# A change to a kernel

A Trainium2 kernel in Tile for eight cores. Each change is traced through the code before it is run; then its result is given, and at the end why.

## The inputs

From the reference program:

~~~python
kernel_name = 'mk_conv_preact_d1_conv_nhwc64_5c4015'
_drawn_inputs = setup_float32
def setup_float32(seed: int = 0):
    np.random.seed(seed)
    _w = jnp.asarray
    def _rec_inputs():
        import jax
        import jax.numpy as jnp
        _gk = jax.random.key(0)
        x = -0.0004039 + 1 * jax.random.normal(jax.random.fold_in(_gk, 1), (1, 512, 384, 64), jnp.float32)
        return x
    x = _rec_inputs()
    def _L0_conv_setup():
        import jax, jax.numpy as jnp
        import numpy as np
        INF = 1000000000.0
        EPS = 1e-05
        def layer_norm(x, g, b):
            mu = jnp.mean(x, axis=-1, keepdims=True)
            var = jnp.mean(jnp.square(x - mu), axis=-1, keepdims=True)
            return (x - mu) * jax.lax.rsqrt(var + EPS) * g + b
        key = jax.random.key(0)
        ks = jax.random.split(key, 12)
        B, S, N = (1, 512, 384)
        c_in, c_hid, c_z, H = (64, 32, 128, 8)
        d = c_hid * H
        sc = lambda fan: 1.0 / np.sqrt(fan)
        return {'m': jax.random.normal(ks[0], (B, S, N, c_in), jnp.float32), 'z': jax.random.normal(ks[1], (B, N, N, c_z), jnp.float32), 'mask': jnp.ones((B, N, N), jnp.float32), 'gamma_m': jnp.ones((c_in,), jnp.float32), 'beta_m': jnp.zeros((c_in,), jnp.float32), 'gamma_z': jnp.ones((c_z,), jnp.float32), 'beta_z': jnp.zeros((c_z,), jnp.float32), 'w_z': jax.random.normal(ks[2], (c_z, H), jnp.float32) * sc(c_z), 'b_z': jnp.zeros((H,), jnp.float32), 'w_v': jax.random.normal(ks[3], (c_in, d), jnp.float32) * sc(c_in), 'b_v': jnp.zeros((d,), jnp.float32), 'w_g': jax.random.normal(ks[4], (c_in, d), jnp.float32) * sc(c_in), 'b_g': jnp.zeros((d,), jnp.float32), 'w_o': jax.random.normal(ks[5], (d, c_in), jnp.float32) * sc(d), 'b_o': jnp.zeros((c_in,), jnp.float32)}
    _L0_conv_all = _L0_conv_setup()
    _L0_conv_in = {k: v for k, v in _L0_conv_all.items() if k in ('z', 'mask', 'gamma_m', 'beta_m', 'gamma_z', 'beta_z', 'w_z', 'b_z', 'w_v', 'b_v', 'w_g', 'b_g', 'w_o', 'b_o', )}
    del _L0_conv_all
    return {
        "x": x,
        "L0_conv_z": _L0_conv_in["z"],
        "L0_conv_mask": _L0_conv_in["mask"],
        "L0_conv_gamma_m": _L0_conv_in["gamma_m"],
        "L0_conv_beta_m": _L0_conv_in["beta_m"],
        "L0_conv_gamma_z": _L0_conv_in["gamma_z"],
        "L0_conv_beta_z": _L0_conv_in["beta_z"],
        "L0_conv_w_z": _L0_conv_in["w_z"],
        "L0_conv_b_z": _L0_conv_in["b_z"],
        "L0_conv_w_v": _L0_conv_in["w_v"],
        "L0_conv_b_v": _L0_conv_in["b_v"],
        "L0_conv_w_g": _L0_conv_in["w_g"],
        "L0_conv_b_g": _L0_conv_in["b_g"],
        "L0_conv_w_o": _L0_conv_in["w_o"],
        "L0_conv_b_o": _L0_conv_in["b_o"],
    }
def setup_float32(seed=0):
    import zlib
    import numpy as np
    out = dict(_drawn_inputs(seed))
    spreads = {'L0_conv_gamma_m': (1.0, 0.6),
     'L0_conv_beta_m': (0.0, 0.1),
     'L0_conv_gamma_z': (1.0, 0.6),
     'L0_conv_beta_z': (0.0, 2.0),
     'L0_conv_b_z': (0.0, 2.0),
     'L0_conv_b_v': (0.0, 0.1),
     'L0_conv_b_g': (0.0, 2.0),
     'L0_conv_b_o': (0.0, 0.1)}
    factors = {}
    for name, (base, spread) in spreads.items():
        noise = np.random.default_rng([zlib.crc32(name.encode()), seed]).standard_normal(out[name].shape)
        drawn = base * np.exp(spread * noise) if base else spread * noise
        out[name] = jnp.asarray(drawn.astype(out[name].dtype))
    for name, factor in factors.items():
        out[name] = (out[name] * factor).astype(out[name].dtype)
    return out
def setup_inputs():
    return {k: jnp.asarray(v).astype(jnp.bfloat16) for k, v in setup_float32(0).items()}
~~~

## The kernel

This version passes the check below.

~~~python
from contextlib import ExitStack
import ml_dtypes
import numpy as np
from concourse import mybir
from concourse.libnrt import ArmIdentity
from concourse.replica_groups import get_dma_mask_from_physical
BF = mybir.dt.bfloat16
F32 = mybir.dt.float32
I32 = mybir.dt.int32
ET = mybir.EngineType
AF = mybir.ActivationFunctionType
OP = mybir.AluOpType
AX = mybir.AxisListType
S = 64
N = 384
NQ = 48
H = 8
CHUNKS = [4] * 13 + [2] * 6
VBUFS = 6
LOOKAHEAD = 2
EARLY = 2
NOSYNC = mybir.DependencyInfo(mybir.DependencyClass.NoSync, mybir.DependencyReason.DATA)
def input_shard_spec():
    c = ("core_a", "core_b", "hbm")
    return {
        "x": (None, c, None, None),
        "L0_conv_z": (None, c, None, None),
        "L0_conv_mask": (None, c, None),
    }
class Plan:
    LAT = 0.15
    def __init__(self, rings):
        self.ops, self.rings = [], {r: (n, []) for r, n in rings.items()}
    def op(self, prio, engs, fn, deps=(), takes=None, at=0.0):
        o = {"prio": prio, "engs": engs, "fn": fn, "deps": list(deps), "takes": takes, "users": [], "end": None, "at": at, "n": len(self.ops)}
        self.ops.append(o)
        return o
    def use(self, holder, *ops):
        holder["users"] += ops
    def run(self, tune=()):
        for n, p, e in tune:
            o = self.ops[n]
            o["prio"] = p
            if e:
                o["engs"] = {e: o["engs"][e]}
        free, todo, order = {}, list(self.ops), []
        while todo:
            cand = []
            for o in todo:
                if any(d["end"] is None for d in o["deps"]):
                    continue
                t = max([o["at"]] + [d["end"] + (0.0 if "PE" in o["engs"] and "PE" in d["engs"] else self.LAT) for d in o["deps"]])
                if o["takes"]:
                    n, held = self.rings[o["takes"]]
                    if len(held) >= n:
                        old = held[-n]
                        if any(u["end"] is None for u in old["users"]):
                            continue
                        t = max([t] + [u["end"] + self.LAT for u in old["users"]])
                e, d = min(o["engs"].items(), key=lambda ed: max(t, free.get(ed[0], 0.0)) + ed[1])
                cand.append((max(t, free.get(e, 0.0)), o, e, d))
            assert cand, "no operation can start"
            t0 = min(c[0] for c in cand)
            e0 = min((c for c in cand if c[0] <= t0 + 1e-9), key=lambda c: c[1]["prio"])[2]
            t, o, e, d = min((c for c in cand if c[2] == e0 and c[0] <= t0 + 0.1), key=lambda c: (c[1]["prio"], c[1]["n"]))
            o["end"] = free[e] = t + d
            if o["takes"]:
                self.rings[o["takes"]][1].append(o)
            todo.remove(o)
            order.append((t, len(order), o, e))
        for t, _, o, e in sorted(order, key=lambda r: r[:2]):
            o["fn"](e)
TUNE = ()
def _arm_of_logical():
    return {a.logical: a for a in (ArmIdentity(k, n=128) for k in range(128))}
def kernel(tc, ins, outs):
    nc = tc.nc
    out = outs[0]
    x = ins["x"]
    z = ins["L0_conv_z"]
    mask = ins["L0_conv_mask"]
    arms = _arm_of_logical()
    P64 = np.eye(64) - 1.0 / 64
    P128 = np.eye(128) - 1.0 / 128
    idx = np.arange(128)
    grp = ((idx[:, None] % 64) // 2 == (idx[None, :] % 64) // 2) / 32.0
    pbd = np.kron(np.eye(2), P64)
    pdup = np.concatenate([np.concatenate([P64, P64], 1)] * 2, 0)
    cf = np.concatenate([P128, grp, pbd, pdup], 1).astype(np.float32)
    hot = np.zeros((128, 2, 32))
    for par in range(2):
        for uh in range(2):
            hot[64 * uh:64 * uh + 64, par, 2 * par + uh] = 1.0 / 64
    onesz = np.zeros((128, 4, 32))
    for s_ in range(4):
        onesz[:, s_, 8 * s_:8 * s_ + 8] = 1.0 / 128
    spread = np.zeros((128, 2, 2, 128))
    for hf in range(2):
        for mi2 in range(2):
            for uh in range(2):
                for par in range(2):
                    spread[64 * hf + 32 * mi2 + 2 * par + uh, mi2, uh, 64 * par:64 * par + 64] = 1.0
    cb = np.concatenate([a.reshape(128, -1) for a in (hot, onesz, spread)], 1).astype(ml_dtypes.bfloat16)
    cf_t = nc.inline_tensor(cf, name="tab_f32")
    cb_t = nc.inline_tensor(cb, name="tab_bf16")
    with ExitStack() as st:
        cp = st.enter_context(tc.sbuf_pool(name="consts", bufs=1))
        big = st.enter_context(tc.sbuf_pool(name="big", bufs=1))
        vp = st.enter_context(tc.sbuf_pool(name="vp", bufs=VBUFS))
        lp = st.enter_context(tc.sbuf_pool(name="lp", bufs=2))
        gp = st.enter_context(tc.sbuf_pool(name="gp", bufs=2))
        psB = st.enter_context(tc.psum_pool(name="psB", bufs=2))
        ps0 = ExitStack()
        psC = ps0.enter_context(tc.psum_pool(name="psC", bufs=3))
        psM = ps0.enter_context(tc.psum_pool(name="psM", bufs=1))
        def bank(name, dt=F32, w=512):
            return psM.tile([128, w], dt, tag="m1", name=name)
        def accbank(name):
            return psC.tile([128, 512], F32, tag="acc", name=name)
        def bank2(name, dt=F32, w=512):
            return psB.tile([128, 2, w], dt, tag="b2", name=name)
        def vtile(name):
            return vp.tile([128, 3072], BF, tag="v", name=name)
        def col(name):
            return ins["L0_conv_" + name][:].rearrange("(p o) -> p o", o=1)
        nc.scalar.preload_act_table_set("natural_log_exp_and_others")
        identt = cp.tile([128, 128], BF, name="ident")
        nc.gpsimd.memset(identt[:], 0.0)
        nc.gpsimd.affine_select(out=identt[:], in_=identt[:], compare_op=OP.not_equal, fill=1.0, base=0,
                                pattern=[[-1, 128]], channel_multiplier=1)
        ident = identt[:]
        XC = 8
        xa = []
        for i in range(S // XC):
            t = big.tile([96, XC * 256], BF, tag=f"xa{i}", name="xa")
            nc.sync.dma_start(out=t[:].rearrange("p (s f) -> p s f", s=XC),
                              in_=x[0, i * XC:(i + 1) * XC].rearrange("s (p j) c -> p s (j c)", j=4))
            xa.append(t[:].rearrange("p (s j c) -> p s j c", s=XC, j=4))
        vecs = cp.tile([128, 9], BF, name="vecs")
        wz = cp.tile([128, 8], BF, name="wz")
        wvg = cp.tile([64, 512], BF, name="wvg")
        wo = cp.tile([128, 2, 64], BF, name="wo")
        bo = cp.tile([128, 64], BF, name="bo")
        mk = cp.tile([128, 3, N], BF, name="mk")
        cfs = cp.tile([128, 512], F32, name="cfs")
        cbs = cp.tile([128, cb.shape[1]], BF, name="cbs")
        nc.sync.dma_start(out=wz[:], in_=ins["L0_conv_w_z"][:, :])
        nc.sync.dma_start(out=cfs[:], in_=cf_t[:, :])
        nc.sync.dma_start(out=cbs[:], in_=cb_t[:, :])
        nc.sync.dma_start(out=wvg[:, 0:256], in_=ins["L0_conv_w_v"][:, :])
        nc.sync.dma_start(out=wvg[:, 256:512], in_=ins["L0_conv_w_g"][:, :])
        nc.gpsimd.dma_start(out=vecs[:, 2:3], in_=col("gamma_z"))
        nc.gpsimd.dma_start(out=vecs[0:64, 0:1], in_=col("gamma_m"))
        nc.gpsimd.dma_start(out=vecs[0:64, 1:2], in_=col("beta_m"))
        nc.gpsimd.dma_start(out=vecs[:, 3:4], in_=col("beta_z"))
        nc.gpsimd.dma_start(out=vecs[:, 8:9], in_=ins["L0_conv_b_z"][:].rearrange("(o h e) -> o h e", o=1, e=1).to_broadcast([16, 8, 1]))
        nc.gpsimd.dma_start(out=vecs[:, 4:6], in_=ins["L0_conv_b_v"][:].rearrange("(g p) -> p g", g=2))
        nc.gpsimd.dma_start(out=vecs[:, 6:8], in_=ins["L0_conv_b_g"][:].rearrange("(g p) -> p g", g=2))
        p128 = cfs[:, 0:128]
        grpm = cfs[:, 128:256]
        pbdm = cfs[:, 256:384]
        pdupm = cfs[:, 384:512]
        hots = cbs[:, 0:64].rearrange("p (s m) -> p s m", s=2)
        onesz_s = cbs[:, 64:192].rearrange("p (s m) -> p s m", s=4)
        spreads = cbs[:, 192:704].rearrange("p (a u m) -> p a u m", a=2, u=2)
        stats_all = cp.tile([128, 8, 2], F32, name="stats_all")
        w_all = big.tile([128, 3, 8, 3, H, 16], BF, name="w_all")
        stag = [nc.dram_tensor(f"stag{i}", [8, sc, 128, 192], BF, kind="Internal") for i, sc in enumerate(CHUNKS)]
        cc = st.enter_context(tc.collective(
            replica_groups=[list(range(8))],
            shared_outs=[stats_all[:]] + [w_all[:, g_] for g_ in range(3)] + [t[:] for t in stag],
            sems=4 + len(CHUNKS)))
        zts = [vtile("zt") for _ in range(6)]
        def zload(c8):
            nc.sync.dma_start(out=zts[c8][:].rearrange("p (q f) -> p q f", q=8),
                              in_=z[0, c8 * 8:c8 * 8 + 8].rearrange("q (p j) c -> p q (j c)", j=3))
        for c8 in range(3):
            zload(c8)
        for g_ in range(3):
            for t_ in range(4):
                nc.sync.dma_start(out=mk[32 * t_:32 * t_ + 32, g_, :],
                                  in_=mask[0, 16 * g_:16 * g_ + 16, :].rearrange("(s t o) k -> t s o k", t=4, o=1)[t_].to_broadcast([4, 8, N]))
        st.enter_context(tc.manual_schedule(engines={ET.PE, ET.Activation, ET.DVE, ET.Pool}))
        eps = cp.tile([128, 1], F32, name="eps")
        nc.vector.memset(eps[:], 1e-5)
        vf = cp.tile([128, 9], F32, name="vf")
        gwz = cp.tile([128, 8], F32, name="gwz")
        wzp = cp.tile([128, 4, 32], BF, name="wzp")
        nc.gpsimd.memset(wzp[:], 0.0)
        wzr = cp.tile([128, 16, 8], BF, name="wzr")
        bz = cp.tile([128, 1], F32, name="bz")
        mt = cp.tile([128, 3, N], F32, name="mt")
        gwm = cp.tile([64, 512], F32, name="gwm")
        wc = cp.tile([128, 512], F32, name="wc")
        b0 = cp.tile([128, 4], F32, name="b0")
        def setup_pool(e):
            nc.gpsimd.tensor_copy(out=vf[:, 2:3], in_=vecs[:, 2:3])
            nc.gpsimd.tensor_copy(out=vf[0:64, 0:1], in_=vecs[0:64, 0:1])
            nc.gpsimd.tensor_scalar(out=gwz[:], in0=wz[:], scalar1=vf[:, 2:3], scalar2=None, op0=OP.mult)
            nc.gpsimd.tensor_scalar(out=gwm[:], in0=wvg[:], scalar1=vf[0:64, 0:1], scalar2=None, op0=OP.mult)
            nc.gpsimd.tensor_copy(out=wzr[:], in_=wz[:].rearrange("p (o h) -> p o h", o=1).to_broadcast([128, 16, 8]))
        tl = {}
        def setup_pe(e):
            ps = tl["ps"] = bank("psmall")
            nc.tensor.matmul(ps[:, 0:8], p128, gwz[:], start=True, stop=True)
            nc.tensor.matmul(ps[:, 8:9], wzr[:].rearrange("p t h -> p (t h)"), vecs[:, 3:4], start=True, stop=True)
            for b_ in range(4):
                nc.tensor.matmul(ps[:, 16 + b_:17 + b_], wvg[:, 128 * b_:128 * b_ + 128], vecs[0:64, 1:2], start=True, stop=True)
        def setup_evac(e):
            ps = tl["ps"]
            for s_ in range(4):
                nc.vector.tensor_copy(out=wzp[:, s_, 8 * s_:8 * s_ + 8], in_=ps[:, 0:8])
            nc.vector.tensor_tensor(out=bz[:], in0=ps[:, 8:9], in1=vecs[:, 8:9], op=OP.add)
            nc.vector.tensor_tensor(out=b0[:], in0=ps[:, 16:20], in1=vecs[:, 4:8], op=OP.add)
        def setup_wc(e):
            tl["pwc"] = bank("pwc")
            nc.tensor.matmul(tl["pwc"][:, :], pdupm[0:64, :], gwm[:], start=True, stop=True)
        def setup_wc2(e):
            nc.scalar.copy(out=wc[:], in_=tl["pwc"][:])
        def setup_mask(g_):
            def f(e):
                nc.gpsimd.tensor_scalar(out=mt[:, g_, :], in0=mk[:, g_, :], scalar1=-1.0, scalar2=1e9, op0=OP.add, op1=OP.mult)
            return f
        xT = big.tile([128, 32, N], BF, name="xT")
        bst = cp.tile([128, 28, 6], F32, name="bst")
        acc = cp.tile([128, 2, 4], F32, name="acc")
        nbn = 0
        warm = accbank("warm")
        junk = cp.tile([128, N], BF, name="junk")
        def xtrans(u4):
            def f(e):
                pt = tl["xt", u4] = bank2("xt", BF, 1024)
                for uu in range(4):
                    for j in range(4):
                        for par in range(2):
                            o_ = (uu % 2) * 384 + j * 96
                            nc.tensor.transpose(pt[64 * par:64 * par + 64, uu // 2, o_:o_ + 96], xa[u4][:, 2 * uu + par, j, :], ident[0:96, 0:96])
                if u4 < 7:
                    nc.tensor.matmul(warm[:, 0:512], ident[0:96, :], xa[u4][:, 0:2, :, :].rearrange("p s j c -> p (s j c)"), start=True, stop=True)
            return f
        def xevac(u4):
            def f(e):
                pt, u0 = tl["xt", u4], u4 * 4
                nc.scalar.copy(out=xT[:, u0:u0 + 2, :].rearrange("p u (n j) -> p u j n", j=4),
                               in_=pt[:, 0, 0:768].rearrange("p (u j n) -> p u j n", u=2, j=4))
                nc.scalar.copy(out=xT[:, u0 + 2, :].rearrange("p (n j) -> p j n", j=4),
                               in_=pt[:, 1, 0:384].rearrange("p (j n) -> p j n", j=4))
                dst = xT[:, u0 + 3, :].rearrange("p (n j) -> p j n", j=4)
                src = pt[:, 1, 384:768].rearrange("p (j n) -> p j n", j=4)
                if u4 % 2:
                    nc.scalar.activation(out=dst, in_=src, func=AF.Copy, accum_out=acc[:, 0, u4 // 2:u4 // 2 + 1])
                    nc.scalar.activation(out=junk[:], in_=pt[:, 1, 384:768], func=AF.Square, accum_out=acc[:, 1, u4 // 2:u4 // 2 + 1])
                else:
                    nc.scalar.copy(out=dst, in_=src)
            return f
        def xstat(u4):
            def f(e):
                for uu in range(4 - u4 % 2):
                    nc.vector.bn_stats(out=bst[:, 4 * u4 - u4 // 2 + uu, :], in_=xT[:, u4 * 4 + uu, :])
            return f
        mv = cp.tile([128, 4], F32, name="mv")
        mine = cp.tile([128, 2], F32, name="mine")
        def xmine(e):
            nc.vector.bn_aggr(out=mv[:, 0:2], in_=bst[:].rearrange("p a b -> p (a b)"))
            nc.vector.scalar_tensor_tensor(out=mv[:, 1:2], in0=mv[:, 0:1], scalar=mv[:, 0:1], in1=mv[:, 1:2], op0=OP.mult, op1=OP.add)
            nc.vector.tensor_reduce(out=mv[:, 2:4], in_=acc[:], axis=AX.X, op=OP.add)
            nc.vector.tensor_scalar(out=mv[:, 2:4], in0=mv[:, 2:4], scalar1=1.0 / (32 * N), scalar2=None, op0=OP.mult)
            nc.vector.scalar_tensor_tensor(out=mine[:], in0=mv[:, 0:2], scalar=28.0 / 32, in1=mv[:, 2:4], op0=OP.mult, op1=OP.add)
        def xsend(e):
            i1 = cc.remote_dma_broadcast_einops(stats_all[:], mine[:], remote_sem=cc.sems[0], repeat="R p f -> S p R f")
            cc.wait_inc(cc.sems[0], i1, acquire=[stats_all[:]])
            for c8 in range(3, 6):
                nc.gpsimd.tensor_copy(out=zts[c8][0:1, 0:1], in_=mine[0:1, 0:1])
                zload(c8)
            nc.gpsimd.dma_start(out=wo[:], in_=ins["L0_conv_w_o"][:, :].rearrange("(g p) c -> p g c", g=2))
            nc.gpsimd.dma_start(out=bo[:], in_=ins["L0_conv_b_o"][:].rearrange("(o c) -> o c", o=1).to_broadcast([128, 64]))
        ssum = cp.tile([128, 2], F32, name="ssum")
        gst = cp.tile([128, 6], F32, name="gst")
        gsd = cp.tile([128, 1], F32, name="gsd")
        w1 = cp.tile([128, 64], BF, name="w1")
        bvec = cp.tile([128, 1], F32, name="bvec")
        weff = cp.tile([128, 512], BF, name="weff")
        negm, rgn = gst[:, 2:3], gst[:, 4:5]
        def gn1(e):
            nc.vector.tensor_reduce(out=ssum[:], in_=stats_all[:].rearrange("p r f -> p f r"), axis=AX.X, op=OP.add)
        def gn2(e):
            pg = tl["pg"] = bank("pg")
            nc.tensor.matmul(pg[:, 0:2], grpm, ssum[:], start=True, stop=True)
        def gn3(e):
            nc.vector.tensor_copy(out=gst[:, 0:2], in_=tl["pg"][:, 0:2])
            nc.vector.tensor_scalar(out=gst[:, 2:3], in0=gst[:, 0:1], scalar1=-1.0, scalar2=None, op0=OP.mult)
            nc.vector.scalar_tensor_tensor(out=gst[:, 3:4], in0=gst[:, 2:3], scalar=gst[:, 0:1], in1=gst[:, 1:2], op0=OP.mult, op1=OP.add)
        def gn4(e):
            nc.scalar.activation(out=gsd[:], in_=gst[:, 3:4], func=AF.Ln, bias=eps[:])
            nc.scalar.activation(out=gst[:, 4:5], in_=gsd[:], func=AF.Exp, scale=-0.5)
        def gn5(e):
            nc.vector.tensor_tensor(out=gst[:, 5:6], in0=gst[:, 2:3], in1=gst[:, 4:5], op=OP.mult)
            nc.vector.tensor_scalar(out=w1[:], in0=pdupm[:, 0:64], scalar1=rgn, scalar2=None, op0=OP.mult)
        def gn6(e):
            pbs = tl["pbs"] = bank("pbs")
            nc.tensor.matmul(pbs[:, 0:1], pbdm, gst[:, 5:6], start=True, stop=True)
        def gn7(e):
            nc.vector.tensor_copy(out=bvec[:], in_=tl["pbs"][:, 0:1])
        def gn8(e):
            nc.vector.tensor_scalar(out=weff[:], in0=wc[:], scalar1=rgn, scalar2=None, op0=OP.mult)
        vq = {}
        rstds = [lp.tile([128, N], BF, tag=f"rstd{mg}", bufs=1, name="rstd") for mg in range(4)]
        def ln_xc(m):
            def f(e):
                xc = tl["xc", m] = bank2("xc")
                for uh in range(2):
                    for par in range(2):
                        nc.tensor.matmul(xc[64 * uh:64 * uh + 64, par, 0:N], w1[64 * par:64 * par + 64, :],
                                         xT[64 * par:64 * par + 64, 2 * m + uh, :], start=True, stop=True)
            return f
        def ln_sq(m):
            def f(e):
                sq = tl["sq", m] = lp.tile([128, 2, N], BF, name="sq", bufs=7)
                nc.scalar.activation(out=sq[:], in_=tl["xc", m][:, :, 0:N], func=AF.Square, bias=bvec[:])
            return f
        def ln_var(mg):
            def f(e):
                va = tl["va", mg] = bank("va")
                for par in range(2):
                    for mi in range(4):
                        nc.tensor.matmul(va[32 * mi:32 * mi + 32, 0:N], hots[:, par, :], tl["sq", 4 * mg + mi][:, par, :], start=(par == 0), stop=(par == 1))
            return f
        def ln_rstd(mg):
            def f(e):
                lnv = lp.tile([128, N], F32, name="lnv", bufs=1)
                nc.scalar.activation(out=lnv[:], in_=tl["va", mg][:, 0:N], func=AF.Ln, bias=eps[:])
                nc.scalar.activation(out=rstds[mg][:], in_=lnv[:], func=AF.Exp, scale=-0.5)
            return f
        def ln_bc(m):
            mg, mi = m // 4, m % 4
            hf = 64 * (mi // 2)
            bc = tl["bc", m] = bank2("bc")
            for uh in range(2):
                nc.tensor.matmul(bc[:, uh, 0:N], spreads[hf:hf + 64, mi % 2, uh, :], rstds[mg][hf:hf + 64, :], start=True, stop=True)
        def ln_mul(m):
            xs = xT[:, 2 * m:2 * m + 2, :]
            nc.vector.scalar_tensor_tensor(out=xs, in0=xs, scalar=negm, in1=tl["bc", m][:, :, 0:N], op0=OP.add, op1=OP.mult)
        newton = []
        def ln_units(mg):
            us = []
            for mi in range(4):
                us.append(lambda m=4 * mg + mi: (ln_xc(m)(0), ln_sq(m)(0)))
            d = {}
            def fin():
                ln_var(mg)(0)
                for k in ("nva", "nya", "nta"):
                    d[k] = lp.tile([128, N], F32, name=k, bufs=1)
                nc.scalar.activation(out=d["nva"][:], in_=tl["va", mg][:, 0:N], func=AF.Identity, bias=eps[:])
            def guess():
                nc.gpsimd.tensor_scalar(out=d["nya"][:].bitcast(I32), in0=d["nva"][:].bitcast(I32), scalar1=-0.5, scalar2=float(0x5F3759DF),
                                        op0=OP.mult, op1=OP.add)
            def step(a, last):
                va, ya, ta = d["nva"], d["nya"], d["nta"]
                if a == 0:
                    nc.gpsimd.tensor_tensor(out=ta[:], in0=ya[:], in1=ya[:], op=OP.mult)
                    nc.gpsimd.tensor_tensor(out=ta[:], in0=ta[:], in1=va[:], op=OP.mult)
                else:
                    nc.gpsimd.tensor_scalar(out=ta[:], in0=ta[:], scalar1=-0.5, scalar2=1.5, op0=OP.mult, op1=OP.add)
                    nc.gpsimd.tensor_tensor(out=rstds[mg][:] if last else ya[:], in0=ya[:], in1=ta[:], op=OP.mult)
                    if last:
                        rb_store(mg)
            newton.extend([guess] + [lambda a=a, i=i: step(a, i == 1) for i in range(2) for a in range(2)])
            return us + [fin]
        def v_mm(m, half):
            if half == 0:
                vq[m] = vtile("v")[:].rearrange("p (b i d) -> p b i d", b=2, i=6)
            pv = tl["pv", m, half] = bank2("pv")
            for a in range(2):
                i = half * 2 + a
                uh, kt = i // 3, i % 3
                for par in range(2):
                    nc.tensor.matmul(pv[:, par, a * 256:a * 256 + 256],
                                     xT[64 * par:64 * par + 64, 2 * m + uh, kt * 128:kt * 128 + 128],
                                     weff[64 * par:64 * par + 64, 0:256], start=True, stop=True)
        def v_evac(m, half, e="ACT"):
            dst = vq[m][:, :, half * 2:half * 2 + 2, :].rearrange("p b a d -> p b (a d)")
            pv = tl["pv", m, half]
            if e == "DVE":
                nc.vector.tensor_copy(out=dst, in_=pv[:])
            else:
                nc.scalar.copy(out=dst, in_=pv[:])
        rbs = {}
        rsd = {}
        def rb_store(mg):
            rsd[mg] = tc.dram_tile([128, N], BF, name=f"rsd{mg}")
            nc.sync.dma_start(out=rsd[mg][:], in_=rstds[mg][:])
        def rb_load(m):
            rb = rbs[m] = gp.tile([128, 2, N], BF, name="rb", bufs=3)
            for par in range(2):
                for uh in range(2):
                    r = 32 * (m % 4) + 2 * par + uh
                    nc.sync.dma_start(out=rb[64 * par:64 * par + 64, uh, :], in_=rsd[m // 4][r:r + 1, :].to_broadcast([64, N]))
        def lnmul(m):
            xs = xT[:, 2 * m:2 * m + 2, :]
            nc.vector.scalar_tensor_tensor(out=xs, in0=xs, scalar=negm, in1=rbs.pop(m)[:], op0=OP.add, op1=OP.mult)
        def v_part(m, half):
            v_mm(m, half)
            v_evac(m, half)
        def vunits(m):
            return [lambda: lnmul(m)] + [lambda h_=h_: v_part(m, h_) for h_ in range(3)]
        wmine = [cp.tile([128, 3, H, 16], BF, name=f"wmine{g_}") for g_ in range(3)]
        zst = ExitStack()
        zp = zst.enter_context(tc.sbuf_pool(name="zp", bufs=4))
        zs = zst.enter_context(tc.sbuf_pool(name="zs", bufs=2))
        zTs, sqz, accs, lgt = {}, {}, {}, {}
        def ztrans(c):
            def f(e):
                zt = zts[c // 2][:].rearrange("p (q j c) -> p q j c", q=8, j=3)
                pz = tl["pz", c] = bank2("pz", BF, 1024)
                for q_ in range(4):
                    for j in range(3):
                        o_ = (q_ % 2) * 384 + j * 128
                        nc.tensor.transpose(pz[:, q_ // 2, o_:o_ + 128], zt[:, (c % 2) * 4 + q_, j, :], ident)
            return f
        def zcopy(c):
            def f(e):
                zTs[c] = zp.tile([128, 4, N], BF, name="zT")
                dst, src = zTs[c][:].rearrange("p (a b) n -> p a (b n)", a=2), tl["pz", c][:, :, 0:768]
                if e == "DVE":
                    nc.vector.tensor_copy(out=dst, in_=src)
                else:
                    nc.scalar.copy(out=dst, in_=src)
            return f
        def zsquare(c):
            def f(e):
                sqz[c] = zp.tile([128, 4, N], BF, name="sqz", bufs=4)
                if e == "ACT":
                    nc.scalar.activation(out=sqz[c][:], in_=zTs[c][:], func=AF.Square)
                else:
                    eng = nc.vector if e == "DVE" else nc.gpsimd
                    eng.tensor_tensor(out=sqz[c][:], in0=zTs[c][:], in1=zTs[c][:], op=OP.mult)
            return f
        def zmm(which, c):
            def f(e):
                g_, c4 = c // 4, c % 4
                for w_ in which:
                    if c4 == 0:
                        accs[w_, g_] = accbank("z" + w_)
                    lhs, rhs = {"l": (wzp, zTs), "m": (onesz_s, zTs), "e": (onesz_s, sqz)}[w_]
                    for t_ in range(4):
                        nc.tensor.matmul(accs[w_, g_][32 * t_:32 * t_ + 32, 0:N], lhs[:, c4, :], rhs[c][:, t_, :], start=(c4 == 0), stop=(c4 == 3))
            return f
        softc = {}
        def soft(g_):
            d = {}
            def zs_t(k, tag=None, w=N, dt=F32):
                d[k] = zs.tile([128, w], dt, tag=tag or k, name=k)
                return d[k]
            def m2(e):
                nc.scalar.activation(out=zs_t("m2")[:], in_=accs["m", g_][:, 0:N], func=AF.Square)
            def va(e):
                nc.vector.tensor_tensor(out=zs_t("zva")[:], in0=accs["e", g_][:, 0:N], in1=d["m2"][:], op=OP.subtract)
            def ln(e):
                nc.scalar.activation(out=zs_t("sdz", "m2")[:], in_=d["zva"][:], func=AF.Ln, bias=eps[:])
            def rz(e):
                nc.scalar.activation(out=zs_t("rz", "zva")[:], in_=d["sdz"][:], func=AF.Exp, scale=-0.5)
            def plc(e):
                zs_t("lgc")
                if e == "ACT":
                    nc.scalar.copy(out=d["lgc"][:], in_=accs["l", g_][:, 0:N])
                else:
                    nc.vector.tensor_copy(out=d["lgc"][:], in_=accs["l", g_][:, 0:N])
            def lg(e):
                nc.vector.tensor_tensor(out=zs_t("lg")[:], in0=d["lgc"][:], in1=d["rz"][:], op=OP.mult)
            def lg2(e):
                nc.vector.scalar_tensor_tensor(out=zs_t("lg2")[:], in0=d["lg"][:], scalar=bz[:], in1=mt[:, g_, :].rearrange("p (n j) -> p j n", j=3),
                                               op0=OP.add, op1=OP.add)
            def nmx(e):
                nc.vector.tensor_reduce(out=zs_t("nmx", w=1)[:], in_=d["lg2"][:], axis=AX.X, op=OP.max, negate=True)
            def ex(e):
                zs_t("ex", "lg")
                zs_t("sm", w=1)
                nc.scalar.activation(out=d["ex"][:], in_=d["lg2"][:], func=AF.Exp, bias=d["nmx"][:], accum_out=d["sm"][:])
            def wn(e):
                nc.vector.reciprocal(out=zs_t("rs", w=1)[:], in_=d["sm"][:])
                zs_t("wn", dt=BF)
                nc.vector.tensor_scalar(out=d["wn"][:].rearrange("p (n j) -> p j n", j=3), in0=d["ex"][:].rearrange("p (j n) -> p j n", j=3), scalar1=d["rs"][:], scalar2=None, op0=OP.mult)
            def pw(e):
                d["pw"] = bank("pw", BF, 1024)
                for kt in range(3):
                    nc.tensor.transpose(d["pw"][:, kt * 128:kt * 128 + 128], d["wn"][:, kt * 128:kt * 128 + 128], ident)
            def wm(e):
                for kt in range(3):
                    nc.vector.tensor_copy(
                        out=wmine[g_][:, kt].rearrange("p h (s t) -> p t s h", t=4),
                        in_=d["pw"][:, kt * 128:kt * 128 + 128].rearrange("p (t s h) -> p t s h", t=4, s=4))
            def bcast(e):
                n_ = cc.remote_dma_broadcast_einops(
                    w_all[:, g_].rearrange("p r a b c -> p r (a b c)"), wmine[g_][:].rearrange("p a b c -> p (a b c)"),
                    remote_sem=cc.sems[1 + g_], repeat="R p f -> S p R f")
                cc.wait_inc(cc.sems[1 + g_], n_, acquire=[w_all[:, g_]])
            softc[g_] = plc
            return [("ACT", .37, m2), ("DVE", .47, va), ("ACT", .51, ln), ("ACT", .41, rz), ("DVE", .47, lg), ("DVE", .40, lg2),
                    ("DVE", .47, nmx), ("ACT", .60, ex), ("DVE", .70, wn), ("PE", .25, pw), ("DVE", .60, wm), ("POOL", .40, bcast)]
        gts = {}
        def gate_mm(pr, hg):
            if hg == 0:
                gts[pr] = gp.tile([128, 2, 2, N], BF, name="g")
            pgt = tl["pgt", pr, hg] = bank2("pgt")
            for par in range(2):
                nc.tensor.matmul(pgt[:, par, 0:N], weff[64 * par:64 * par + 64, 256 + 128 * hg:384 + 128 * hg],
                                 xT[64 * par:64 * par + 64, pr, :], start=True, stop=True)
        def gate_act(pr, hg):
            nc.scalar.activation(out=gts[pr][:, hg], in_=tl["pgt", pr, hg][:, :, 0:N], func=AF.Sigmoid, bias=b0[:, 2 + hg:3 + hg])
        plan = Plan({"b2": 2, "m1": 1, "acc": 3, "zT": 4, "sqz": 4, "sq": 7})
        P, U = plan.op, plan.use
        spool = P(1, {"POOL": 1.5}, setup_pool, at=13.0)
        xs_, xe_ = [], []
        for u4 in range(8):
            t_ = P(0, {"PE": 1.6}, xtrans(u4), at=3.4 + 1.2 * u4, takes="b2")
            e_ = P(0, {"ACT": 1.98 if u4 % 2 else 1.45}, xevac(u4), [t_])
            U(t_, e_)
            xe_.append(e_)
            xs_.append(P(0, {"DVE": 0.47 * (4 - u4 % 2)}, xstat(u4), [e_]))
        xm = P(0, {"DVE": 0.9}, xmine, xs_)
        xsnd = P(0, {"POOL": 2.0}, xsend, [xm])
        spe = P(1, {"PE": 0.3}, setup_pe, [spool], takes="m1", at=14.0)
        sev = P(1, {"DVE": 0.5}, setup_evac, [spe])
        U(spe, sev)
        smask = [P(0.9, {"POOL": 0.4}, setup_mask(g_), at=26.0) for g_ in range(3)]
        a_ = P(0.95, {"PE": 1.2}, setup_wc, [sev], takes="m1", at=15.0)
        swc = P(0.95, {"ACT": 0.48}, setup_wc2, [a_, xe_[7]])
        U(a_, swc)
        E_, zl_, zt_all = {}, {}, []
        for c in range(12):
            t_ = P(1, {"PE": 0.9}, ztrans(c), [xs_[7] if False else xe_[min(7, 4 + c)]] + ([xm] if c > 5 else []),
                   takes="b2", at=[17, 19.4, 21.8, 28.5, 30.9, 33.3][c // 2])
            zt_all.append(t_)
            c_ = P(1, {"DVE": 0.87, "ACT": 1.35}, zcopy(c), [t_], takes="zT")
            U(t_, c_)
            q_ = P(1.1, {"ACT": 1.39, "DVE": 0.88, "POOL": 3.06}, zsquare(c), [c_], takes="sqz")
            g_ = c // 4
            pre = [E_[4 * g_ - 1], softs[g_ - 1]["plc"], softs[g_ - 1]["m2"]] if c % 4 == 0 and c else []
            epre = [softs[g_ - 1]["va"]] if c % 4 == 0 and c else []
            if c % 4:
                pre = [l_]
            l_ = P(1.2, {"PE": 0.55}, zmm("lm", c), [c_, sev] + pre)
            E_[c] = P(1.3, {"PE": 0.3}, zmm("e", c), [q_, l_] + ([E_[c - 1]] if c % 4 else epre))
            U(c_, q_, l_)
            U(q_, E_[c])
            if c == 0:
                softs = {}
            if c % 4 == 3:
                steps = soft(g_)
                pc_ = P(0.4, {"DVE": 0.47, "ACT": 0.42}, softc[g_], [l_])
                prev, named = [l_], {"plc": pc_}
                for k_, (eng, dur, fn) in enumerate(steps):
                    extra = {1: [E_[c]], 4: [pc_], 5: [smask[g_]]}.get(k_, [])
                    o_ = P(0.5, {eng: dur}, fn, prev + extra, takes="m1" if eng == "PE" else None)
                    if eng == "DVE" and k_ == 10:
                        U(pw_, o_)
                    if eng == "PE":
                        pw_ = o_
                    named[fn.__name__] = o_
                    prev = [o_]
                softs[g_] = named
        g1 = P(0.6, {"DVE": 0.1}, gn1, [xsnd], at=28.0)
        g2 = P(0.6, {"PE": 0.1}, gn2, [g1], takes="m1")
        g3 = P(0.6, {"DVE": 0.6}, gn3, [g2])
        U(g2, g3)
        g4 = P(0.6, {"ACT": 0.5}, gn4, [g3])
        g5 = P(0.6, {"DVE": 0.3}, gn5, [g4])
        g6 = P(0.6, {"PE": 0.1}, gn6, [g5], takes="m1")
        g7 = P(0.6, {"DVE": 0.1}, gn7, [g6])
        U(g6, g7)
        g8 = P(0.7, {"DVE": 0.4}, gn8, [g4, swc])
        rs_ = []
        for mg in range(EARLY):
            sq_ = []
            for mi in range(4):
                m = 4 * mg + mi
                x_ = P(2 + mg, {"PE": 0.35}, ln_xc(m), [g5], takes="b2")
                q_ = P(2 + mg, {"ACT": 0.79}, ln_sq(m), [x_, g7], takes="sq")
                U(x_, q_)
                sq_.append(q_)
            v_ = P(2 + mg, {"PE": 0.6}, ln_var(mg), sq_, takes="m1")
            for q_ in sq_:
                U(q_, v_)
            r_ = P(2 + mg, {"ACT": 0.88}, ln_rstd(mg), [v_])
            U(v_, r_)
            rs_.append(r_)
        netw = P(0, {"NET": 2.6}, lambda e: None, [softs[2]["bcast"]])
        tab = P(4.6, {"ACT": 1.28}, lambda e: nc.scalar.preload_act_table_set("sigmoid_and_others"), rs_ + [softs[g_]["ex"] for g_ in range(3)])
        evs = []
        for m in range(LOOKAHEAD):
            b_ = P(4.5 + m / 8, {"PE": 0.5}, lambda e, m=m: ln_bc(m), [rs_[m // 4]], takes="b2")
            x_ = P(4.5 + m / 8, {"DVE": 0.93}, lambda e, m=m: ln_mul(m), [b_])
            U(b_, x_)
            for h_ in range(3):
                a_ = P(4.5 + m / 8, {"PE": 0.4}, lambda e, m=m, h_=h_: v_mm(m, h_), [x_, g8, zt_all[2 * m + 1]], takes="b2")
                c_ = P(4.5 + m / 8, {"ACT": 0.91, "DVE": 1.1}, lambda e, m=m, h_=h_: v_evac(m, h_, e), [a_])
                U(a_, c_)
                evs.append(c_)
            if m == 0:
                gt_ = []
                for hg in range(2):
                    a_ = P(4.6, {"PE": 0.3}, lambda e, hg=hg: gate_mm(0, hg), [x_, g8], takes="b2")
                    gt_.append(P(4.6, {"ACT": 0.8}, lambda e, hg=hg: gate_act(0, hg), [a_, tab]))
                    U(a_, gt_[-1])
        first = P(0, {"PE": 0.01}, lambda e: None, [netw] + evs[:3] + gt_[:1])
        plan.run(TUNE)
        zst.close()
        ps0.close()
        x2 = []
        for i in range(S // XC):
            t = big.tile([128, XC * 192], BF, tag=f"xa{i}", name="x2")
            nc.gpsimd.tensor_copy(out=t[0:1, 0:1], in_=w_all[0:1, 2, 0, 0, 0, 0:1])
            nc.sync.dma_start(out=t[:].rearrange("p (s f) -> p s f", s=XC),
                              in_=x[0, i * XC:(i + 1) * XC].rearrange("s (p j) c -> p s (j c)", j=3))
            x2.append(t[:].rearrange("p (s f) -> p s f", s=XC))
        psA = st.enter_context(tc.psum_pool(name="psA", bufs=4))
        def bank(name):
            return psA.tile([128, 512], F32, tag="a1", name=name)
        ap = st.enter_context(tc.sbuf_pool(name="ap", bufs=2))
        def send(ch, ost):
            sc = CHUNKS[ch]
            s0 = sum(CHUNKS[:ch])
            for arm in tc.SwitchCoreId([ET.Pool, ET.SP], n=128):
                r = arm.logical % 8
                root = arms[arm.logical - r]
                if r != 0:
                    cc.remote_dma(stag[ch][r].rearrange("s p f -> p s f"), ost[:],
                                  remote_sem=cc.sems[4 + ch], pid=root.pa.pnc, routing_id=root.pa.rid,
                                  dma_engine_mask=get_dma_mask_from_physical(arm.pa.phys, root.pa.phys))
                else:
                    cc.wait_entry_barrier(synchronizes=[stag[ch][:]])
                    n = sum(get_dma_mask_from_physical(arms[arm.logical + k].pa.phys, arm.pa.phys).bit_count() for k in range(1, 8))
                    nc.sync.dma_start(out=out[0, s0:s0 + sc].rearrange("s (p j) c -> p s (j c)", p=128), in_=ost[:])
                    cc.wait_inc(cc.sems[4 + ch], n, acquire=[stag[ch][:]])
                    nc.sync.dma_start(
                        out=out[0].rearrange("(r s) q c -> r s (q c)", r=8)[1:8, s0:s0 + sc, :].rearrange("r s f -> r (s f)"),
                        in_=stag[ch][1:8].rearrange("r s p f -> r (s p f)"))
        ogs = {}
        state = {"ch": 0, "left": CHUNKS[0], "ost": None}
        pending = []
        def gate(pr, hg):
            if pr < 32:
                gate_mm(pr, hg)
                gate_act(pr, hg)
        def attend(pr, par, hg):
            m, uh = pr // 2, pr % 2
            if par == 0 and hg == 0:
                ogs[pr] = ap.tile([128, 2, 2, N], BF, name="og")
            pa = bank("pa")
            for kt in range(3):
                for hl in range(4):
                    h = hg * 4 + hl
                    nc.tensor.matmul(pa[32 * hl:32 * hl + 32, 0:N].rearrange("p (r g q) -> p r g q", r=8, g=3),
                                     vq[m][:, par, uh * 3 + kt, 32 * h:32 * h + 32],
                                     w_all[:, :, :, kt, h, :].rearrange("p g r q -> p r g q"), start=(kt == 0), stop=(kt == 2))
            nc.vector.scalar_tensor_tensor(out=ogs[pr][:, hg, par, :], in0=pa[:, 0:N], scalar=b0[:, hg:hg + 1],
                                           in1=gts[pr][:, hg, par, :], op0=OP.add, op1=OP.mult)
        x2bs = {}
        def residual(pr):
            if pr >= 32:
                return
            s0 = 2 * pr
            x2b = x2bs[pr] = ap.tile([128, 2, 192], BF, name="x2b", bufs=4)
            nc.gpsimd.tensor_tensor(out=x2b[:].rearrange("p s (j c) -> p (s j) c", c=64),
                                    in0=x2[s0 // XC][:, s0 % XC:s0 % XC + 2, :].rearrange("p s (j c) -> p (s j) c", c=64),
                                    in1=bo[:].rearrange("p (o c) -> p o c", o=1).to_broadcast([128, 6, 64]), op=OP.add)
        def project(pr):
            ch, left = state["ch"], state["left"]
            if left == CHUNKS[ch]:
                state["ost"] = ap.tile([128, CHUNKS[ch], 192], BF, name="ost", bufs=6)
            ost = state["ost"]
            s_in = CHUNKS[ch] - left
            x2b = x2bs.pop(pr)
            og = ogs.pop(pr)
            po = bank("po")
            for par in range(2):
                for j in range(3):
                    for hg in range(2):
                        nc.tensor.matmul(po[:, par * 192 + j * 64:par * 192 + j * 64 + 64],
                                         og[:, hg, par, :].rearrange("p (n j) -> p j n", j=3)[:, j, :],
                                         wo[:, hg, :], start=(hg == 0), stop=(hg == 1))
            nc.vector.tensor_tensor(out=ost[:, s_in:s_in + 2, :].rearrange("p s f -> p (s f)"), in0=po[:, 0:384],
                                    in1=x2b[:].rearrange("p s f -> p (s f)"), op=OP.add)
            state["left"] = left - 2
            if pending:
                send(*pending.pop())
            if state["left"] == 0:
                pending.append((ch, ost))
                state["ch"] = ch + 1
                state["left"] = CHUNKS[ch + 1] if ch + 1 < len(CHUNKS) else 0
        extra, lus = [], []
        for mg in range(EARLY):
            rb_store(mg)
        rb_load(LOOKAHEAD)
        residual(0)
        residual(1)
        for pr in range(32):
            if pr % 2 == 0 and pr // 2 + LOOKAHEAD + 1 < 16:
                rb_load(pr // 2 + LOOKAHEAD + 1)
            if pr % 2 == 0 and pr // 2 + LOOKAHEAD < 16:
                extra += vunits(pr // 2 + LOOKAHEAD)
            if pr in (0, 8):
                lus += ln_units(2 + pr // 8)
            for par in range(2):
                gate(pr + 1, par)
                if extra:
                    extra.pop(0)()
                attend(pr, par, 0)
                if lus and par == 1:
                    lus.pop(0)()
                attend(pr, par, 1)
                if par == 0 and pr > 0:
                    project(pr - 1)
                if par == 1:
                    residual(pr + 2)
                if newton and not lus:
                    newton.pop(0)()
        project(31)
        for p_ in pending:
            send(*p_)
~~~

## The check

Each version is built for the chip and then run in the instruction-level simulator with its race detector on. The run must end, and the outputs must be finite and agree with the reference within bounds. A version can fail by a data race, a semaphore race, a deadlock, NaN or inf, wrong values, a read of memory that it has not written, or a refusal by the build. The simulator fills memory that was never written with NaN and refuses most reads of bytes that still belong to an earlier tile. Tile gives a tile its slot at its first write; tiles of one tag take their slots in the order in which the code first writes them, while other ready work may be reordered; a deadlock over slots is found when the kernel is built.

## Change 1, to the kernel above

~~~diff
--- before.py
+++ after.py
@@ -15,7 +15,7 @@
 N = 384
 NQ = 48
 H = 8
-CHUNKS = [4] * 13 + [2] * 6
+CHUNKS = [4] * 14 + [2] * 4
 VBUFS = 6
 LOOKAHEAD = 2
 EARLY = 2
@@ -397,10 +397,10 @@
                     nc.sync.dma_start(out=rb[64 * par:64 * par + 64, uh, :], in_=rsd[m // 4][r:r + 1, :].to_broadcast([64, N]))
         def lnmul(m):
             xs = xT[:, 2 * m:2 * m + 2, :]
-            nc.vector.scalar_tensor_tensor(out=xs, in0=xs, scalar=negm, in1=rbs.pop(m)[:], op0=OP.add, op1=OP.mult)
+            nc.gpsimd.scalar_tensor_tensor(out=xs, in0=xs, scalar=negm, in1=rbs.pop(m)[:], op0=OP.add, op1=OP.mult)
         def v_part(m, half):
             v_mm(m, half)
-            v_evac(m, half)
+            v_evac(m, half, "ACT" if half else "DVE")
         def vunits(m):
             return [lambda: lnmul(m)] + [lambda h_=h_: v_part(m, h_) for h_ in range(3)]
         wmine = [cp.tile([128, 3, H, 16], BF, name=f"wmine{g_}") for g_ in range(3)]
~~~

### Trace

1. Hunks in order.
 - `CHUNKS` goes from 13 fours and 6 twos to 14 fours and 4 twos. It sizes `stag`, `sems=4 + len(CHUNKS)`, `ost` and the `send` row ranges.
 - `lnmul` moves from `nc.vector` to `nc.gpsimd`. It touches `xT`, `negm` and tag `rb` (bufs 3).
 - `v_part` evacuates half 0 on DVE and halves 1 and 2 on ACT. It touches tags `b2` and `v`.

2. Chunk totals. Before: 52 + 12 = 64. After: 56 + 8 = 64 = S. There are 18 chunks, so 22 semaphores and indices 4 to 21; `remote_sem=cc.sems[4 + ch]` peaks at `sems[21]`. The range fits.

3. Does `project` keep its bookkeeping? Chunk 0 covers pr 0 and 1, chunk 13 covers pr 26 and 27, and chunks 14 to 17 cover pr 28 to 31 singly. Project 1 appends (0, ost), and project 2 pops it in `send(*pending.pop())`. In the tail, project 30 sends chunk 15 and appends 16; project 31 sends 16 and appends 17; the closing loop sends 17. At ch 17 the guard `if ch + 1 < len(CHUNKS) else 0` gives 0. Each semaphore serves one chunk. Rows for ch 17 are s0 = 62, sc = 2, ending at 64.

4. Slots of `ost`: 6, sized to the largest [128, 4, 192]. Neither size nor count changes. Chunk 14 reuses chunk 8's slot, whose reader is the send traced ten or more pairs earlier. Tile orders the reuse.

5. Is the new `lnmul` legal in memory? `in0` and `out` are `xT`, SBUF BF16 [128, 2, 384]; `in1` is `rb`, `gp.tile([128, 2, N], BF...)`, SBUF; `negm` is `gst[:, 2:3]`, SBUF F32 [128, 1]. No operand is in PSUM, so the Trainium skill's ban on GpSimd touching PSUM is met. The other function, `ln_mul`, reads `tl["bc", m]` in PSUM and stays on `nc.vector`.

6. Is the opcode allowed on Pool? Elsewhere Pool runs `tensor_tensor` and `tensor_scalar` with a pointer scalar, but no `scalar_tensor_tensor`. The Trainium skill lists neither support nor refusal, so this stays open as a build risk. Values: add then mult in fp32 with BF16 output is the same arithmetic.

7. Who writes `rb` before the read? `rb_load(2)` precedes the loop. At pr 0, `rb_load(3)` is traced, then `vunits(2)` and its `lnmul(2)`. At pr 12, `lnmul(8)` uses the load traced at pr 10. For mg 2, the five `lus` end at pr 4 and the five newton calls end by pr 6 or 7, so `rsd[2]` exists. For mg 3, `lus` ends at pr 12 and newton at pr 14, before `rb_load(12)` at pr 18. The reuse of a slot by `rb_load(m)` waits for `lnmul(m-3)`, traced four pairs earlier and now read by Pool; Tile supplies that cross-engine wait.

8. Does `xT` gain a race? Earlier readers such as `ln_xc(m)` on PE come before `lnmul(m)` in the trace, and later readers `v_mm` and `gate_mm` after it. Its partitions match input to output, so each Q7 core touches only its own 16 partitions. `negm` comes from DVE in `gn3`, with a tracked dependency.

9. Can Pool now close a cycle? Pool carries newton, `residual`, the `send` arms and now `lnmul`. `lnmul(m)` waits on SP loads; those wait on `rb_store`, itself, for mg 2 and 3, behind newton work traced earlier. A send waits for `ost` from an earlier `project`. On the root, Pool or SP may stall for seven peers' chunks, but the peers' `cc.remote_dma` branch waits for nothing the root produces mid-loop beyond the entry barrier. `residual(pr + 2)` needs x2b's slot from pair pr-2, whose project was traced at pr-1. All waits point backwards in code order; the cost is time.

10. `v_evac(m, 0, "DVE")`: half 0 is falsy, so `"DVE"` is chosen and `nc.vector.tensor_copy(out=dst, in_=pv[:])` runs; source [128, 2, 512] F32, destination 2 x 512 BF16. The plan already offers this form. Could DVE deadlock on `b2`? PE order is `v_mm`, then `attend`; the copy follows its matmuls and precedes the `attend` multiply on DVE. The next `pv` frees after either engine's read. The `v` slot's first write stays half 0, then ACT writes disjoint i ranges 2-3 and 4-5.

11. Weighing. The chunk arithmetic closes, and the DVE copy is legal. The riskiest access is Pool's in-place write of `xT`; all-SBUF operands and tracked dependencies between `ln_xc`, `lnmul` and `v_mm` close it for ordering. What remains is whether the build takes this opcode on Pool, which no visible line denies. A pass is forecast, with a build refusal as the main alternative.

Verdict before the run: it passes the check (chance of passing: 63 in 100).

### Result

The version was refused by the build.

~~~text
ValueError: I-1254: Engine Pool is invalid for TensorScalarPtr instruction. Must be DVE. A scalar_tensor_tensor runs only on the Vector engine (DVE), and the compiler refuses the program. Use nc.vector.scalar_tensor_tensor
~~~

## Trying a fix

Step 6 left this open. I-1254 names Pool and TensorScalarPtr: the refused line is `nc.gpsimd.scalar_tensor_tensor` in `lnmul`, the only such call on Pool. A repair keeping `lnmul` there must use Pool forms printed elsewhere: `tensor_scalar` adding `negm`, then `tensor_tensor` multiplying by `rb`.

~~~diff
--- before.py
+++ after.py
@@ -398,5 +398,6 @@
         def lnmul(m):
             xs = xT[:, 2 * m:2 * m + 2, :]
-            nc.gpsimd.scalar_tensor_tensor(out=xs, in0=xs, scalar=negm, in1=rbs.pop(m)[:], op0=OP.add, op1=OP.mult)
+            nc.gpsimd.tensor_scalar(out=xs, in0=xs, scalar1=negm, scalar2=None, op0=OP.add)
+            nc.gpsimd.tensor_tensor(out=xs, in0=xs, in1=rbs.pop(m)[:], op=OP.mult)
         def v_part(m, half):
             v_mm(m, half)
~~~

Both forms already run on Pool, and every operand lies in SBUF. No slot or buffer is added, and Tile orders the two in-place writes of `xT`. The new risk is one extra BF16 rounding between add and multiply; the group mean is close to zero, so the values should stay within bounds. The chunk totals, hidden so far by the refusal, still sum to 64. A second fault behind it is the smaller chance. Chance of passing: 87 in 100.

The patched version passed the check.

The run confirms that the build takes the two Pool instructions in `lnmul` and that the values stay within bounds despite the extra BF16 rounding of the sum; it was not run on a chip. The patch cures the fault for the check and keeps `lnmul` on Pool, giving up only the fused form. No run tested the `CHUNKS` hunk or the `v_part` hunk alone, and no other printed line needs mending.

## Why change 1 failed

The rule is the message's own: `scalar_tensor_tensor` runs only on the Vector engine, wherever its operands lie. Before change 1 the same call in `lnmul` was issued through `nc.vector`, and that alone protected it. Memory, shapes and order play no part in the refusal.

On a chip. The build refuses this version, so no program exists and nothing reaches a chip.

The trace in hindsight. Step 6 reached the deciding place and stopped short; step 11 then took "no visible line denies" as grounds for a pass. That forecast needed the combined opcode to be legal on Pool, and no printed line shows that it is. The code held a warning, though no proof: `ln_mul`, `lg2`, `xmine`, `gn3` and `attend` all use `nc.vector` for this call.

Step 9 also does not say how Pool may stall on the root for the peers' chunks: it is not at `cc.wait_inc` itself. `cc.wait_inc` there only declares a count; the later DMA that reads `stag[ch][1:8]`, issued with `nc.sync`, is what waits. The patched version's pass does not rest on this point.

To carry over. When a change moves an instruction to another engine, check that this exact opcode is accepted there, not just its operand memories and component operations; `scalar_tensor_tensor` is refused on Pool, while the `tensor_scalar` add and the `tensor_tensor` multiply of the patch are accepted.
